# Sandwich-normalised decay-scan mixer followed by a top-2 gated expert layer

A Trainium2 kernel in raw Bass, and a series of changes to it. Each change is traced through the code, then its result is given.

The kernel normalises eight batches of 512 tokens, mixes them with a shift and a decay scan, and routes each token to two of eight experts whose rows are gathered through DRAM in 71 tiles of 128. All compute engines walk one slot loop, `slots()`, with t from -32 to 75, and each engine does its own share of batch work and tile work per slot. ScalarE takes each tile's result out of PSUM in `take_y`, GpSimd scatters it to `pair_rows` in `send_y`, and SP reads the rows back in five groups of batches. In the tail, VectorE sums each token's pair and takes statistics, GpSimd computes the inverse deviation in `one_over_sd`, ScalarE normalises in `normalise4`, and the result is added to `x` and written out. Semaphores with running counts, such as `d["m"]`, `d["scaled"]`, `d["inv"]` and `d["nm"]`, order these steps within VectorE and across engines.

## The inputs

The reference program's inputs, by name, type and shape:

~~~text
L0_attn_x: float32 [8, 512, 128]
L0_attn_W_in: float32 [128, 128]
L0_attn_b_in: float32 [128]
L0_attn_W_out: float32 [128, 128]
L0_attn_b_out: float32 [128]
L0_attn_decay: float32 []
L0_attn_mix: float32 []
L0_ffn_gate_kernel: float32 [128, 8]
L0_ffn_w0: float32 [8, 128, 512]
L0_ffn_w1: float32 [8, 128, 512]
L0_ffn_wo: float32 [8, 512, 128]
~~~

## The kernel

This version passes the check below. Parts that the changes do not touch are left out, as marked.

~~~python
from contextlib import ExitStack
import concourse.bass as bass
from concourse import mybir
F32 = mybir.dt.float32
F32R = mybir.dt.float32r
BF16 = mybir.dt.bfloat16
I32 = mybir.dt.int32
U32 = mybir.dt.uint32
ALU = mybir.AluOpType
ACT = mybir.ActivationFunctionType
AX = mybir.AxisListType
P = 128
B, S, D = 8, 512, 128
E, F, K = 8, 512, 2
T = B * S
G = S // P
FC = F // P
EPS = 1e-5
REGION = T + P
ROW = D + 2
TILES = T * K // P + E - 1
SPARE = TILES - T * K // P
NO_PAIR = 2 * K * T
WCOLS = E * F
W_CHUNKS = WCOLS // D
BIAS_ROWS = 96
STEP = 8
PHASES = B - 1
FULL_TILES = STEP * (PHASES - 1)
LAST_TILES = TILES - FULL_TILES
OLD_TILES = FULL_TILES + STEP + E - 1
ROUNDS = range(-4, PHASES - 1)
RING = 16
Y_SLOTS = 4
PAIRS = 4
ROOT1, ROOT2, ROOT3 = 5, 4, 3
W_SPLITS = 8
GROUPS = ((0, 1), (1, 3), (3, 5), (5, 7), (7, 8))
def sandwich_kernel(nc, x_in, w_in_in, b_in_in, w_out_in, b_out_in, decay_in, mix_in,
                    gate_in, w0_in, w1_in, wo_in, out):
    ctx = ExitStack()
    with ctx:
        def sb(name, shape, dt=F32):
            return ctx.enter_context(nc.sbuf_tensor("sb_" + name, shape, dt))
        def sem(name):
            return ctx.enter_context(nc.semaphore(name))
        def pair(name, shape, dt=F32):
            return [sb(f"{name}{n}", shape, dt) for n in range(2)]
        expert_rows = nc.dram_tensor("expert_rows", [E * REGION + SPARE * P, ROW], F32)
        pair_rows = nc.dram_tensor("pair_rows", [T * K, D], F32)
# ... lines 51 to 140 left out
        def pairs_of(first, end):
            if first in (5, 6):
                return early[:, (first - 5) * pair_cols:(end - 5) * pair_cols]
            at = 4 * F + min(first, 5) * pair_cols
            return w_raw[:, at:at + (end - first) * pair_cols]
        def pair_tile(n, k):
            at = (n % G * K + k) * D
            return pairs_in[n // G][:, at:at + D]
# ... lines 149 to 152 left out
        bank = [ctx.enter_context(nc.psum_tensor(f"bank{n}", [P, 512], F32)) for n in range(8)]
        p_xeT, p_l1, p_l2, p_gatedT = bank[:4]
        p_y = bank[4:6]
        p_wT = bank[5]
        def p_first(b):
            return bank[4] if b in (1, 3) else bank[6]
        def p_second(b):
            return bank[5] if b == 1 else bank[7]
        def before_in(bank_of, b):
            return max([n for n in range(b) if bank_of(n) is bank_of(b)], default=-1)
        s_x = [sem(f"x_in{n}") for n in range(5)]
        s_small, s_bias_in = sem("small_in"), sem("bias_in")
        s_w_in = [sem("w0_in"), sem("w1_in"), sem("wo_in")]
        s_w_hi, s_w0_lo, s_w1_lo = sem("w_hi"), sem("w0_lo"), sem("w1_lo")
        s_pool_const, s_pool_step, s_const = sem("pool_const"), sem("pool_step"), sem("const")
        s_wT_ps, s_wT = sem("wT_ps"), sem("wT")
        s_apart = sem("waited_apart")
        names_a = ("stats1 mv1 sd1 rs1 xn1 xn1T_ps shifted mixed hidden_ps hidden states attn_ps "
                   "nm1 nm3 stats2 mv2 sd2 rs2 x1 nm2 stats3 mv3 sd3 rs3 xn2 "
                   "xn2T_ps xn2T gate_ps gap top8 choice choice_f onehot taken total "
                   "rank_ps rank place4 place count late1 late2 late3 late_rs1 late_rs2 late_rs3")
        a = {n: sem("a_" + n) for n in names_a.split()}
        s_sent = [sem("rows_sent_even"), sem("rows_sent_odd")]
        s_spare, s_pads = sem("spare_rows"), sem("pads")
        s_b, s_table = sem("table_step"), sem("table")
        names_c = "xeT_ps x_hi x_lo l1_ps l2_ps silu gated gatedT_ps gatedT y_ps y not_first y_pair"
        c = {n: sem("c_" + n) for n in names_c.split()}
        s_rows_in = [sem(f"tile_in{n}") for n in range(RING)]
        s_y_sent = [sem(f"y_sent{n}") for n in range(Y_SLOTS)]
        names_d = "out_end m stats mv scaled sd inv rs nm normed out x1"
        d = {n: sem("d_" + n) for n in names_d.split()}
        s_exp, s_weight = sem("exp"), sem("weight")
        s_pairs_in = [sem(f"pairs_in{n}") for n in range(len(GROUPS))]
        s_out = sem("out_written")
        def wait(eng, s, value):
            if value > 0:
                eng.wait_ge(s, value)
        def wait_apart(eng, s, value):
            eng.wait_ge(s, value).then_inc(s_apart, 1)
        def sent_by(b):
            return 16 * K * G * (b // 2 + 1)
        def tiles_of_phase(p):
            first = STEP * (p - 1)
            return range(first, first + STEP if p < PHASES else TILES)
        def w_split(n):
            size = 2 * W_CHUNKS // W_SPLITS
            return n * size, size
        def subtract_hi(eng, first, size):
            span = slice(first, first + size)
            return eng.tensor_tensor(w_parts[:, span, 1, :], w_raw_chunks[:, span],
                                     w_parts[:, span, 0, :].bitcast(F32), ALU.subtract)
        def x_tile(b, j):
            return x[:, b * G + j, :]
        def sums(n):
            return pair_tile(n, 0)
        def normed_of(first, end):
            return pairs_of(first, end).rearrange("p (n k d) -> p n k d", k=K, d=D)[:, :, 0, :]
        def slots():
            for t in range(STEP * ROUNDS[0], TILES + 5):
                yield t // STEP, t % STEP, t
        def is_tile(t):
            return 0 <= t < TILES
        def is_batch(b):
            return 0 <= b < B
        block = ctx.enter_context(nc.Block())
        @block.sync
        def _(sp):
            tokens = x_in.rearrange("b (j p) d -> p (b j) d", p=P)
            def load_x(n, first, end):
                sp.dma_start(x[:, first * G:end * G],
                             tokens[:, first * G:end * G]).then_inc(s_x[n], 16)
            def load_w(n, w):
                sp.dma_start(w_raw[:, n * WCOLS:(n + 1) * WCOLS].rearrange(
                    "p (e f) -> p e f", e=E), w.rearrange("e d f -> d e f")
                             ).then_inc(s_w_in[n], 16)
            load_x(0, 0, 1)
            sp.dma_start(gate[:], gate_in).then_inc(s_small, 16)
            sp.dma_start(b_rows[:], b_out_in.rearrange("(o n) -> o n", o=1).broadcast_to(
                [BIAS_ROWS, D])).then_inc(s_bias_in, 16)
            load_x(1, 1, 2)
            sp.wait_ge(s_small, 16 * 6)
            load_w(0, w0_in)
            load_x(2, 2, 3)
            load_x(3, 3, 4)
            load_w(1, w1_in)
            load_x(4, 4, B)
            sp.dma_start(w_raw[:, 2 * WCOLS:].rearrange("p (e c n) -> p e c n", e=E, c=FC),
                         wo_in.rearrange("e (c p) n -> p e c n", p=P)).then_inc(s_w_in[2], 16)
            def load_tile(t):
                first = sp.value_load(tile_row_i[0:1, t:t + 1], min_val=0,
                                      max_val=E * REGION + (SPARE - 1) * P)
                sp.dma_start(taken_rows[:, t % RING, :],
                             expert_rows[bass.ds(first, P), :]).then_inc(s_rows_in[t % RING], 16)
            for p in range(1, PHASES + 1):
                if p == PHASES:
                    sp.wait_ge(a["count"], B)
                    for e in range(E):
                        first = sp.value_load(pad_start_i[0:1, e:e + 1], min_val=e * REGION,
                                              max_val=e * REGION + T)
                        sp.dma_start(expert_rows[bass.ds(first, P), :],
                                     pad_row[:]).then_inc(s_pads, 16)
                sp.wait_ge(s_table, p)
                sp.wait_ge(s_sent[p % 2], sent_by(p))
                sp.wait_ge(s_sent[1 - p % 2], sent_by(p - 1))
                if p == PHASES:
                    sp.wait_ge(s_pads, 16 * E)
                    sp.wait_ge(s_spare, 16 * SPARE)
                for t in tiles_of_phase(p):
                    wait(sp, c["y_pair"], (t - RING) // PAIRS + 1)
                    load_tile(t)
            def wait_sent(tiles):
                for n in range(Y_SLOTS):
                    sp.wait_ge(s_y_sent[n], 16 * len(range(n, tiles, Y_SLOTS)))
            wait_sent(OLD_TILES)
            pairs = pair_rows[:].rearrange("(b p n) d -> p b (n d)", b=B, p=P)
            for g, (first, end) in enumerate(GROUPS):
                if end == B:
                    wait_sent(TILES)
                sp.dma_start(pairs_of(first, end).rearrange("p (b n) -> p b n", b=end - first),
                             pairs[:, first:end]).then_inc(s_pairs_in[g], 16)
            results = out.rearrange("b (j p) d -> p b j d", p=P)
            for g, (first, end) in enumerate(GROUPS):
                if g < len(GROUPS) - 1:
                    sp.wait_ge(d["out"], g + 1)
                else:
                    sp.wait_ge(d["out_end"], 1)
                sp.dma_start(results[:, first:end],
                             x[:, first * G:end * G].rearrange("p (b j) d -> p b j d", j=G)
                             ).then_inc(s_out, 16)
            sp.wait_ge(s_out, 16 * len(GROUPS))
        @block.gpsimd
        def _(pool):
            pool.memset(ident[:], 0.0)
            pool.memset(before_b[:], 1.0)
            pool.memset(ones_f[:], 1.0)
            pool.memset(ones_b[:], 1.0)
            pool.memset(pad_row[:], 0.0).then_inc(s_pool_step, 1)
            pool.wait_ge(s_pool_step, 1)
            pool.affine_select(out=ident[:], in_=ident[:], compare_op=ALU.not_equal, fill=1.0,
                               base=0, pattern=[[-1, P]], channel_multiplier=1)
            pool.affine_select(out=before_b[:], in_=before_b[:], compare_op=ALU.is_gt, fill=0.0,
                               base=0, pattern=[[1, P]], channel_multiplier=-1)
            pool.memset(pad_row[:, D:D + 1], float(NO_PAIR))
            pool.iota(expert_i[:], pattern=[[1, E]], base=0, channel_multiplier=0)
            pool.iota(token2_i[:].rearrange("p (b j) -> p b j", b=B),
# ... lines 298 to 301 left out
            for n in range(SPARE):
                first = E * REGION + n * P
                pool.dma_start(expert_rows[first:first + P, :], pad_row[:]).then_inc(s_spare, 16)
            def late_power(k, late, b, mv, sd, rs):
                pool.wait_ge(a[f"mv{k}"], b + 1)
                pool.tensor_tensor(sd[:], mv[:, :, 1], eps[:].broadcast_to([P, G]),
                                   ALU.add).then_inc(a[f"late{k}"], 1)
                pool.wait_ge(a[f"late{k}"], late + 1)
                pool.tensor_tensor(rs[:], sd[:], minus_half[:].broadcast_to([P, G]),
                                   ALU.pow).then_inc(a[f"late_rs{k}"], 1)
            def send_row(b, n):
# ... lines 313 to 321 left out
            def send_y(t):
                if not is_tile(t):
                    return
                slot, group = t % Y_SLOTS, t // PAIRS
                wait_apart(pool, c["y_pair"], group + 1)
                wait_apart(pool, c["y"], t + 1)
                pool.indirect_dma_start(
                    pair_rows[:, :],
                    bass.IndirectOffsetOnAxis(
                        ap=y_pair[group % 2][:, t % PAIRS:t % PAIRS + 1], axis=0),
                    y_rows[slot][:], None, bounds_check=T * K - 1,
                    oob_is_err=False).then_inc(s_y_sent[slot], 16)
            def a_slot(k, s):
                b1, b2, sent = k + 4, k + 3, k + 2
                if k == -4 and s == 4:
                    for n in range(W_SPLITS // 2):
                        pool.wait_ge(s_w_hi, n + 1)
                        first, size = w_split(n)
                        subtract_hi(pool, first, size // 2)
                        subtract_hi(pool, first + size // 2, size // 2).then_inc(s_w0_lo, 1)
                if s == 0:
                    send_row(sent, 0)
                elif s == 1:
                    if is_batch(b2) and b2 >= ROOT3:
                        late_power(3, b2 - ROOT3, b2, mv3[b2 % 2], sd3[b2 % 2], rs3[b2 % 2])
                    send_row(sent, 1)
                elif s == 2:
                    send_row(sent, 2)
                    send_row(sent, 3)
                elif s == 3:
                    send_row(sent, 4)
                    b = b1 + 1
                    if is_batch(b) and b >= ROOT1:
                        late_power(1, b - ROOT1, b, mv1[b % 2], sd1[b % 2], rs1[b % 2])
                elif s == 4:
                    send_row(sent, 5)
                    send_row(sent, 6)
                elif s == 5:
                    send_row(sent, 7)
                elif s == 7:
                    if is_batch(b1) and b1 >= ROOT2:
                        late_power(2, b1 - ROOT2, b1, mv2[b1 % 2], sd2[b1 % 2], rs2[b1 % 2])
            def one_over_sd(g, first, end):
                pool.wait_ge(d["scaled"], g + 1)
                pool.tensor_tensor(
                    sd4[:, first * G:end * G], scaled_var[:, first * G:end * G],
                    eps[:].broadcast_to([P, (end - first) * G]), ALU.add).then_inc(d["sd"], 1)
                pool.wait_ge(d["sd"], g + 1)
                pool.tensor_tensor(
                    inv4[:, first * G:end * G], sd4[:, first * G:end * G],
                    minus_half[:].broadcast_to([P, (end - first) * G]),
                    ALU.pow).then_inc(d["inv"], 1)
            for k, s, t in slots():
                send_y(t - 4)
                a_slot(k, s)
                if t == OLD_TILES + 8:
                    one_over_sd(0, *GROUPS[0])
            for g, (first, end) in enumerate(GROUPS[:-1]):
                one_over_sd(g + 1, *GROUPS[g + 1])
                pool.wait_ge(d["normed"], g + 1)
                pool.tensor_tensor(x[:, first * G:end * G], x[:, first * G:end * G],
                                   normed_of(first, end), ALU.add).then_inc(d["out"], 1)
        @block.scalar
        def _(act):
            for to, of in ((decay, decay_in), (mix, mix_in)):
                act.dma_start(to[:], of.rearrange("(o n) -> o n", o=1).broadcast_to(
                    [P, 1])).then_inc(s_small, 16)
            act.dma_start(w_in[:], w_in_in).then_inc(s_small, 16)
            act.dma_start(w_out[:], w_out_in).then_inc(s_small, 16)
            act.dma_start(b_in[:], b_in_in.rearrange("(p o) -> p o", o=1)).then_inc(s_small, 16)
            act.wait_ge(s_const, 1)
            def root(k, b, mv, sd):
                act.wait_ge(a[f"mv{k}"], b + 1)
                act.activation(sd[b % 2][:], mv[b % 2][:, :, 1], ACT.Sqrt,
                               bias=eps[:]).then_inc(a[f"sd{k}"], 1)
            def normalise1(b, first, end):
                if first == 0:
                    act.wait_ge(a["nm1"], b + 1)
                for j in range(first, end):
                    last = act.activation(xn1[:, j, :], x_tile(b, j), ACT.Identity,
                                          scale=rs1[b % 2][:, j:j + 1],
                                          bias=nm1[b % 2][:, j:j + 1])
                if end == G:
                    last.then_inc(a["xn1"], 1)
            def shift(b):
                if b == 0:
                    act.wait_ge(s_const, 2)
                act.wait_ge(a["xn1T_ps"], b + 1)
                act.activation(shifted[:, 1:S], p_first(b)[:, 0:S - 1], ACT.Copy,
                               scale=one_minus_mix[:]).then_inc(a["shifted"], 1)
            def relu(b):
                act.wait_ge(a["hidden_ps"], b + 1)
                act.activation(hidden, p_first(b)[:], ACT.Relu,
                               bias=b_in[:]).then_inc(a["hidden"], 1)
            def normalise3(b, first, end):
                n = b % 2
                if first == 0:
                    if b >= 2:
                        act.wait_ge(s_sent[n], sent_by(b - 2))
                    act.activation(row[n][:, :, D], token2_f[:, b * G:(b + 1) * G], ACT.Copy)
                    act.wait_ge(a["nm3"], b + 1)
                for j in range(first, end):
                    last = act.activation(row[n][:, j, 0:D], x_tile(b, j), ACT.Identity,
                                          scale=rs3[n][:, j:j + 1], bias=nm3[n][:, j:j + 1])
                if end == G:
                    last.then_inc(a["xn2"], 1)
            def turned(b):
                act.wait_ge(a["xn2T_ps"], b + 1)
                act.activation(xn2T, p_second(b)[:], ACT.Copy).then_inc(a["xn2T"], 1)
            def round_w(n):
                first, size = w_split(n)
                if n % (W_SPLITS // 2) == 0:
                    act.wait_ge(s_w_in[n // (W_SPLITS // 2)], 16)
                act.activation(w_parts[:, first:first + size, 0, :],
                               w_raw_chunks[:, first:first + size],
                               ACT.Copy).then_inc(s_w_hi, 1)
            def a_slot(k, s, part):
                b1, b2 = k + 4, k + 3
                if part == 0:
                    if s == 2 and is_batch(b1):
                        shift(b1)
                    elif s == 4 and is_batch(b1):
                        relu(b1)
                    elif s == 5 and is_batch(b2):
                        turned(b2)
                    elif s == 6 and is_batch(b1 + 1):
                        normalise1(b1 + 1, 1, 2)
                elif part == 1:
                    if s == 3 and is_batch(b2):
                        normalise3(b2, 0, 1)
                    elif s == 4 and is_batch(b2) and b2 >= ROOT3:
                        normalise3(b2, 3, 4)
                    elif s == 6 and is_batch(b1 + 1):
                        normalise1(b1 + 1, 2, 3)
                else:
                    if s == 1 and 0 <= b2 < ROOT3:
                        root(3, b2, mv3, sd3)
                    elif s == 3 and is_batch(b2):
                        normalise3(b2, 1, G if b2 < ROOT3 else 3)
                    elif s == 4 and b1 + 1 < ROOT1:
                        root(1, b1 + 1, mv1, sd1)
                    elif s == 5 and is_batch(b1 + 1):
                        normalise1(b1 + 1, 0, 1)
                    elif s == 6 and is_batch(b1 + 1):
                        normalise1(b1 + 1, 3, 4)
                    elif s == 7 and 0 <= b1 < ROOT2:
                        root(2, b1, mv2, sd2)
                    if k == -4 and s == 4:
                        round_w(0)
                        round_w(1)
                    elif k == -4 and s == 5:
                        round_w(2)
                    elif k == -4 and s == 7:
                        round_w(3)
                    elif k == -3 and s == 5:
                        round_w(4)
                        round_w(5)
                    elif k == -3 and s == 7:
                        round_w(6)
                    elif k == -2 and s == 5:
                        round_w(7)
                    elif k == -1 and s == 7:
                        act.activation(unused[:], eps[:], ACT.Silu)
            def first_part(t):
                if is_tile(t):
                    act.wait_ge(c["xeT_ps"], t + 1)
                    act.activation(x_hi[t % 2][:], p_xeT[:, 0:P], ACT.Copy).then_inc(c["x_hi"], 1)
            def gate_curve(t):
                if is_tile(t):
                    act.wait_ge(c["l1_ps"], t + 1)
                    act.activation(silu[t % 2][:], p_l1[:], ACT.Silu).then_inc(c["silu"], 1)
            def gated_turned(t):
                if is_tile(t):
                    act.wait_ge(c["gatedT_ps"], t + 1)
                    act.activation(gatedT[t % 2][:], p_gatedT[:],
                                   ACT.Copy).then_inc(c["gatedT"], 1)
            def take_y(t):
                if is_tile(t):
                    act.wait_ge(c["y_ps"], t + 1)
                    wait(act, s_y_sent[t % Y_SLOTS], 16 * (t // Y_SLOTS))
                    act.activation(y_rows[t % Y_SLOTS][:], p_y[t % 2][:, 0:D],
                                   ACT.Copy).then_inc(c["y"], 1)
            def normalise4(g, first, end):
                act.wait_ge(d["nm"], g + 1)
                for n in range(first * G, end * G):
                    last = act.activation(sums(n), sums(n), ACT.Identity,
                                          scale=rs4[:, n:n + 1], bias=nm4[:, n:n + 1])
                last.then_inc(d["normed"], 1)
            root(1, 0, mv1, sd1)
            normalise1(0, 0, G)
            for k, s, t in slots():
                first_part(t)
                take_y(t - 4)
                if t == OLD_TILES - 4:
                    act.wait_ge(a["gap"], B)
                    act.activation(weight[:, 1, :], logit_gap[:], ACT.Tanh,
                                   scale=0.5).then_inc(s_exp, 1)
                elif t == TILES + 2:
                    normalise4(0, *GROUPS[0])
# ... lines 521 to 529 left out
        def _(dve):
# ... lines 531 to 538 left out
            def constants():
                dve.wait_ge(s_pool_const, 1)
                dve.tensor_copy(expert_f[:], expert_i[:])
                dve.tensor_scalar(region_f[:], expert_i[:], float(REGION), None, ALU.mult)
                dve.tensor_copy(token2_f[:], token2_i[:])
                dve.tensor_copy(tile_f[:], tile_i[:])
                dve.wait_ge(s_small, 16 * 6)
                dve.tensor_scalar(one_minus_mix[:], mix[:], -1.0, 1.0, ALU.mult,
                                  ALU.add).then_inc(s_const, 1)
                dve.tensor_scalar(decay_row[:].rearrange("p (j n) -> p j n", j=G),
                                  ones_f[:, None, :].broadcast_to([P, G, P]), decay[:], None,
                                  ALU.mult)
                dve.wait_ge(s_wT_ps, 1)
                dve.tensor_copy(w_inT[:], p_wT[:, 0:D])
                dve.tensor_copy(w_outT[:], p_wT[:, D:2 * D]).then_inc(s_wT, 1)
            def split_bias():
                dve.wait_ge(s_bias_in, 16)
                dve.tensor_copy(b_part[0][:], b_rows[:]).then_inc(s_const, 1)
                dve.wait_ge(s_const, 3)
                dve.tensor_tensor(b_rest[:], b_rows[:], b_part[0][:],
                                  ALU.subtract).then_inc(s_const, 1)
                dve.wait_ge(s_const, 4)
                dve.tensor_copy(b_part[1][:], b_rest[:]).then_inc(s_const, 1)
                dve.wait_ge(s_const, 5)
                dve.tensor_tensor(b_rest2[:], b_rest[:], b_part[1][:],
                                  ALU.subtract).then_inc(s_const, 1)
                dve.wait_ge(s_const, 6)
                dve.tensor_copy(b_part[2][:], b_rest2[:]).then_inc(s_const, 1)
                dve.wait_ge(s_const, 7)
                for n in range(3):
                    last = dve.tensor_copy(b_parts[32 * n:32 * n + 1, :],
                                           b_part[n][32 * n:32 * n + 1, :])
                last.then_inc(s_const, 1)
            def mean_var(k, b, mv, of):
                wait_apart(dve, a[f"stats{k}"], b + 1)
                for j in range(G):
                    last = dve.bn_aggr(mv[b % 2][:, j, :], of[b % 2][:, j, :])
                last.then_inc(a[f"mv{k}"], 1)
            def inverse(k, b, root_last, sd, rs):
                if b < root_last:
                    dve.wait_ge(a[f"sd{k}"], b + 1)
                    dve.reciprocal(rs[b % 2][:], sd[b % 2][:]).then_inc(a[f"rs{k}"], 1)
                    dve.wait_ge(a[f"rs{k}"], b + 1)
                else:
                    dve.wait_ge(a[f"late_rs{k}"], b - root_last + 1)
            def minus_mean_over_sd(nm, b, mv, rs):
                return dve.scalar_tensor_tensor(out=nm, in0=mv[b % 2][:, :, 0], scalar=-1.0,
                                                in1=rs[b % 2][:], op0=ALU.mult, op1=ALU.mult)
            def sums1(b):
                if b < len(s_x):
                    dve.wait_ge(s_x[b], 16)
                for j in range(G):
                    last = dve.bn_stats(stats1[b % 2][:, j, :], x_tile(b, j))
                last.then_inc(a["stats1"], 1)
            def offset1(b):
                inverse(1, b, ROOT1, sd1, rs1)
                minus_mean_over_sd(nm1[b % 2][:], b, mv1, rs1).then_inc(a["nm1"], 1)
            def mix_rows(b):
                dve.wait_ge(a["shifted"], b + 1)
                dve.scalar_tensor_tensor(out=mixed, in0=p_first(b)[:], scalar=mix[:],
                                         in1=shifted, op0=ALU.mult,
                                         op1=ALU.add).then_inc(a["mixed"], 1)
            def scan(b):
                if b == 0:
                    split_bias()
                dve.wait_ge(a["hidden"], b + 1)
                dve.tensor_tensor_scan(states, decay_row[:], hidden, 0.0, ALU.mult,
                                       ALU.add).then_inc(a["states"], 1)
            def sums2(b):
                wait_apart(dve, a["attn_ps"], b + 1)
                for j in range(G):
                    last = dve.bn_stats(stats2[b % 2][:, j, :],
                                        p_first(b)[:, j * D:(j + 1) * D])
                last.then_inc(a["stats2"], 1)
            def residual(b):
                inverse(2, b, ROOT2, sd2, rs2)
                for j in range(G):
                    last = dve.scalar_tensor_tensor(
                        out=x_tile(b, j), in0=p_first(b)[:, j * D:(j + 1) * D],
                        scalar=rs2[b % 2][:, j:j + 1], in1=x_tile(b, j), op0=ALU.mult,
                        op1=ALU.add)
                last.then_inc(a["x1"], 1)
                minus_mean_over_sd(nm2[:, b * G:(b + 1) * G], b, mv2, rs2).then_inc(a["nm2"], 1)
            def add_nm2(b):
                if b == 0:
                    dve.wait_ge(a["nm2"], B)
                    dve.wait_ge(a["xn2"], B)
                dve.tensor_tensor(x[:, b * G:(b + 1) * G], x[:, b * G:(b + 1) * G],
                                  nm2[:, b * G:(b + 1) * G, None].broadcast_to([P, G, D]),
                                  ALU.add).then_inc(d["x1"], 1)
            def sums3(b):
                wait_apart(dve, a["x1"], b + 1)
                for j in range(G):
                    last = dve.bn_stats(stats3[b % 2][:, j, :], x_tile(b, j))
                last.then_inc(a["stats3"], 1)
            def offset3(b):
                inverse(3, b, ROOT3, sd3, rs3)
                minus_mean_over_sd(nm3[b % 2][:], b, mv3, rs3).then_inc(a["nm3"], 1)
            def logits(b):
                return p_second(b)[:, 0:G * E].rearrange("p (j e) -> p j e", j=G)
            def top(b):
                n = b % 2
# ... lines 641 to 697 left out
            def signal(ins):
                steps[0] += 1
                ins.then_inc(s_b, 1)
                return steps[0]
# ... lines 702 to 713 left out
            def expert_ends(p):
                dve.wait_ge(s_b, done["avail"])
                done["ends"] = signal(dve.tensor_tensor_scan(
                    ends[:, 1:], ones_f[:, 0:E], avail[:], 0.0, ALU.mult, ALU.add))
# ... lines 718 to 782 left out
            def last_ends():
                dve.wait_ge(s_b, done["skip"])
                done["skip"] = signal(dve.tensor_scalar(
                    skip16[:, E - 1:E], skip16[:, E - 1:E], float(-E * REGION), None, ALU.add))
                done["ends"] = signal(dve.tensor_tensor_scan(
                    ends16[:], ones_f[:, 0:2 * E], avail16[:], 0.0, ALU.mult, ALU.add))
# ... lines 789 to 909 left out
            def rest_part(t):
                if is_tile(t):
                    dve.wait_ge(c["x_hi"], t + 1)
                    dve.tensor_tensor(x_lo[t % 2][:], p_xeT[:, 0:P], x_hi[t % 2][:].bitcast(F32),
                                      ALU.subtract).then_inc(c["x_lo"], 1)
            def times_gate_curve(t):
                if is_tile(t):
                    dve.wait_ge(c["silu"], t + 1)
                    dve.wait_ge(c["l2_ps"], t + 1)
                    dve.tensor_tensor(gated[t % 2][:], p_l2[:], silu[t % 2][:],
                                      ALU.mult).then_inc(c["gated"], 1)
            def pairs_of_tiles(t):
                if not is_tile(t) or (t % PAIRS != PAIRS - 1 and t != TILES - 1):
# ... lines 923 to 934 left out
            def weights():
                dve.wait_ge(s_exp, 1)
                dve.tensor_scalar(weight[:, 0, :], weight[:, 1, :], -0.5, 0.5, ALU.mult,
                                  ALU.add).then_inc(s_weight, 1)
                dve.tensor_scalar(half1[:], weight[:, 1, :], 0.5, 0.5, ALU.mult,
                                  ALU.add).then_inc(s_weight, 1)
                dve.wait_ge(s_weight, 2)
                dve.reciprocal(denom[:], weight[:, 0, :]).then_inc(s_weight, 1)
                dve.tensor_tensor(weight0_square[:], weight[:, 0, :], weight[:, 0, :],
                                  ALU.mult).then_inc(s_weight, 1)
                dve.wait_ge(s_weight, 3)
                dve.tensor_tensor(weight[:, 1, :], half1[:], denom[:],
                                  ALU.mult).then_inc(s_weight, 1)
                dve.wait_ge(s_weight, 5)
            def sum_pairs(g, first, end):
                dve.wait_ge(s_pairs_in[g], 16)
                for n in range(first * G, end * G):
                    last = dve.scalar_tensor_tensor(
                        out=sums(n), in0=pair_tile(n, 1),
                        scalar=weight[:, 1, n:n + 1], in1=sums(n), op0=ALU.mult, op1=ALU.add)
                last.then_inc(d["m"], 1)
            def stats_of(g, first, end):
                dve.wait_ge(d["m"], g + 1)
                for n in range(first * G, end * G):
                    last = dve.bn_stats(stats4[:, n, :], sums(n))
                last.then_inc(d["stats"], 1)
            def aggregate(g, first, end):
                dve.wait_ge(d["stats"], g + 1)
                for n in range(first * G, end * G):
                    last = dve.bn_aggr(mv4[:, n, :], stats4[:, n, :])
                last.then_inc(d["mv"], 1)
            def scaled(g, first, end):
                dve.wait_ge(d["mv"], g + 1)
                dve.tensor_tensor(scaled_var[:, first * G:end * G], mv4[:, first * G:end * G, 1],
                                  weight0_square[:, first * G:end * G],
                                  ALU.mult).then_inc(d["scaled"], 1)
            def scale(g, first, end):
                dve.wait_ge(d["inv"], g + 1)
                dve.tensor_tensor(rs4[:, first * G:end * G], inv4[:, first * G:end * G],
                                  weight[:, 0, first * G:end * G], ALU.mult).then_inc(d["rs"], 1)
            def offset(g, first, end):
                dve.wait_ge(d["rs"], g + 1)
                dve.scalar_tensor_tensor(out=nm4[:, first * G:end * G],
                                         in0=mv4[:, first * G:end * G, 0], scalar=-1.0,
                                         in1=rs4[:, first * G:end * G], op0=ALU.mult,
                                         op1=ALU.mult).then_inc(d["nm"], 1)
            sums1(0)
            mean_var(1, 0, mv1, stats1)
            offset1(0)
            constants()
            for k, s, t in slots():
                rest_part(t)
                if k in ROUNDS:
                    a_slot(k, s, 0)
                times_gate_curve(t - 1)
                pairs_of_tiles(t)
                if k in ROUNDS:
                    a_slot(k, s, 1)
                if t == OLD_TILES - 2:
                    weights()
                elif t == OLD_TILES + 6:
                    sum_pairs(0, *GROUPS[0])
                elif t == OLD_TILES + 7:
                    stats_of(0, *GROUPS[0])
                    aggregate(0, *GROUPS[0])
                    scaled(0, *GROUPS[0])
                if t >= FULL_TILES + 4 and t % 2 == 0 and is_batch((t - FULL_TILES) // 2 - 2):
                    add_nm2((t - FULL_TILES) // 2 - 2)
            for g in range(1, len(GROUPS) + 1):
                now, before = (g, *GROUPS[g % len(GROUPS)]), (g - 1, *GROUPS[g - 1])
                if g < len(GROUPS):
                    sum_pairs(*now)
                if g < len(GROUPS):
                    stats_of(*now)
                if g:
                    scale(*before)
                if g < len(GROUPS):
                    aggregate(*now)
                if g:
                    offset(*before)
                if g < len(GROUPS):
                    scaled(*now)
            first, end = GROUPS[-1]
            dve.wait_ge(d["normed"], len(GROUPS))
            dve.tensor_tensor(x[:, first * G:end * G], x[:, first * G:end * G],
                              normed_of(first, end), ALU.add).then_inc(d["out_end"], 1)
        @block.tensor
        def _(pe):
            pe.wait_ge(s_pool_const, 1)
            pe.wait_ge(s_small, 16 * 6)
            pe.transpose(p_wT[:, 0:D], w_in[:], ident[:])
            pe.transpose(p_wT[:, D:2 * D], w_out[:], ident[:]).then_inc(s_wT_ps, 1)
            def turn1(b):
                pe.wait_ge(a["xn1"], b + 1)
                wait(pe, a["x1"], before_in(p_first, b) + 1)
                for j in range(G):
                    last = pe.transpose(p_first(b)[:, j * P:(j + 1) * P], xn1[:, j, :], ident[:])
                last.then_inc(a["xn1T_ps"], 1)
            def times_w_in(b):
                if b == 0:
                    pe.wait_ge(s_wT, 1)
                pe.wait_ge(a["mixed"], b + 1)
                pe.matmul(p_first(b)[:], w_inT[:], mixed, start=True,
                          stop=True).then_inc(a["hidden_ps"], 1)
            def times_w_out(b):
                if b == 0:
                    pe.wait_ge(s_const, 8)
                pe.wait_ge(a["states"], b + 1)
                pe.matmul(p_first(b)[:], ones_b[0:BIAS_ROWS, :],
                          b_parts[:, None, :].broadcast_to([BIAS_ROWS, G, D]), start=True,
                          stop=False)
                for j in range(G):
                    last = pe.matmul(p_first(b)[:, j * D:(j + 1) * D],
                                     states[:, j * P:(j + 1) * P], w_outT[:], start=False,
                                     stop=(j == G - 1))
                last.then_inc(a["attn_ps"], 1)
            def turn2(b):
                pe.wait_ge(a["xn2"], b + 1)
                wait(pe, a["count"], before_in(p_second, b) + 1)
                for j in range(G):
                    last = pe.transpose(p_second(b)[:, j * P:(j + 1) * P], row[b % 2][:, j, 0:D],
                                        ident[:])
                last.then_inc(a["xn2T_ps"], 1)
            def times_gate(b):
                pe.wait_ge(a["xn2T"], b + 1)
                for j in range(G):
                    last = pe.matmul(p_second(b)[:, j * E:(j + 1) * E],
                                     xn2T[:, j * P:(j + 1) * P], gate[:], start=True, stop=True)
                last.then_inc(a["gate_ps"], 1)
            def ranks(b):
                n, p_rank = b % 2, p_second(b)
                pe.wait_ge(a["total"], b + 1)
                pe.matmul(p_rank[:, G * E:(G + 1) * E], ones_b[:], taken[1 - n][:, G, :],
# ... lines 1068 to 1078 left out
            def a_slot(k, s, part):
                b1, b2 = k + 4, k + 3
                if part == 0:
                    if s == 5 and is_batch(b1) and k >= 0:
                        times_w_out(b1)
                    elif s == 7 and is_batch(b2):
                        ranks(b2)
                else:
                    if s == 1 and is_batch(b1):
                        turn1(b1)
                    elif s == 3 and is_batch(b1):
                        times_w_in(b1)
                    elif s == 4 and is_batch(b2):
                        turn2(b2)
                    elif s == 5 and is_batch(b2):
                        times_gate(b2)
                    if s == 5 and is_batch(b1) and k < 0:
                        times_w_out(b1)
            def turn_tile(t):
                if is_tile(t):
                    pe.wait_ge(s_rows_in[t % RING], 16 * (t // RING + 1))
                    pe.transpose(p_xeT[:, 0:P], taken_rows[:, t % RING, 0:D],
                                 ident[:]).then_inc(c["xeT_ps"], 1)
            def layer(to, x_hi, x_lo, first_chunk):
                w_hi, w_lo = (w_parts[:, bass.ds(first_chunk, FC), part, :] for part in (0, 1))
                pe.matmul(to, x_hi, w_hi, start=True, stop=False)
                pe.matmul(to, x_lo, w_hi, start=False, stop=False)
                return pe.matmul(to, x_hi, w_lo, start=False, stop=True)
# ... lines 1107 to 1135 left out
            def last_layer(t):
                if not is_tile(t):
                    return
                if t == 0:
                    pe.wait_ge(s_w_in[2], 16)
                    pe.wait_ge(a["x1"], 4)
                elif t == 1:
                    pe.wait_ge(a["count"], 2)
# ... lines 1144 to 1161 left out
_INS = ["L0_attn_x", "L0_attn_W_in", "L0_attn_b_in", "L0_attn_W_out", "L0_attn_b_out",
        "L0_attn_decay", "L0_attn_mix", "L0_ffn_gate_kernel", "L0_ffn_w0", "L0_ffn_w1",
        "L0_ffn_wo"]
def kernel(**inputs):
# ... lines 1166 to 1171 left out
    for name in _INS:
        array = np.ascontiguousarray(inputs[name]).reshape(np.shape(inputs[name]) or (1,))
        arrays["in_" + name] = array
        args.append(nc.dram_tensor("in_" + name, array.shape, _mybir.dt.from_np(array.dtype),
                                   kind="ExternalInput").ap())
    out = nc.dram_tensor("out_dram", (B, S, D), F32, kind="ExternalOutput").ap()
# ... lines 1178 to 1181 left out
~~~

## The check

Each version is built for the chip and then run in the instruction-level simulator with its race detector on. The run must end, and the outputs must be finite and agree with the reference within bounds. A version can fail by a data race (a PSUM bank conflict among them), a semaphore race, a deadlock, NaN or inf, wrong values, a read of memory that it has not written, or a refusal by the build. The simulator fills memory that was never written with NaN and refuses most reads of bytes that still belong to an earlier tile.

## Change 1, to the kernel above

~~~diff
--- before.py
+++ after.py
@@ -179,11 +179,11 @@
         c = {n: sem("c_" + n) for n in names_c.split()}
         s_rows_in = [sem(f"tile_in{n}") for n in range(RING)]
         s_y_sent = [sem(f"y_sent{n}") for n in range(Y_SLOTS)]
-        names_d = "out_end m stats mv scaled sd inv rs nm normed out x1"
+        names_d = "out_end m stats mv scaled sd inv rs nm normed x1"
         d = {n: sem("d_" + n) for n in names_d.split()}
         s_exp, s_weight = sem("exp"), sem("weight")
         s_pairs_in = [sem(f"pairs_in{n}") for n in range(len(GROUPS))]
-        s_out = sem("out_written")
+        s_base, s_added, s_out = sem("x_written"), sem("out_added"), sem("out_written")
         def wait(eng, s, value):
             if value > 0:
                 eng.wait_ge(s, value)
@@ -263,6 +263,11 @@
             def wait_sent(tiles):
                 for n in range(Y_SLOTS):
                     sp.wait_ge(s_y_sent[n], 16 * len(range(n, tiles, Y_SLOTS)))
+            results = out.rearrange("b (j p) d -> p (b j) d", p=P)
+            for first, end in GROUPS[:-1]:
+                sp.wait_ge(d["x1"], end)
+                sp.dma_start(results[:, first * G:end * G],
+                             x[:, first * G:end * G]).then_inc(s_base, 16)
             wait_sent(OLD_TILES)
             pairs = pair_rows[:].rearrange("(b p n) d -> p b (n d)", b=B, p=P)
             for g, (first, end) in enumerate(GROUPS):
@@ -270,16 +275,12 @@
                     wait_sent(TILES)
                 sp.dma_start(pairs_of(first, end).rearrange("p (b n) -> p b n", b=end - first),
                              pairs[:, first:end]).then_inc(s_pairs_in[g], 16)
-            results = out.rearrange("b (j p) d -> p b j d", p=P)
-            for g, (first, end) in enumerate(GROUPS):
-                if g < len(GROUPS) - 1:
-                    sp.wait_ge(d["out"], g + 1)
-                else:
-                    sp.wait_ge(d["out_end"], 1)
-                sp.dma_start(results[:, first:end],
-                             x[:, first * G:end * G].rearrange("p (b j) d -> p b j d", j=G)
-                             ).then_inc(s_out, 16)
-            sp.wait_ge(s_out, 16 * len(GROUPS))
+            first, end = GROUPS[-1]
+            sp.wait_ge(d["out_end"], 1)
+            sp.dma_start(results[:, first * G:end * G],
+                         x[:, first * G:end * G]).then_inc(s_out, 16)
+            sp.wait_ge(s_added, 16 * len(GROUPS[:-1]))
+            sp.wait_ge(s_out, 16)
         @block.gpsimd
         def _(pool):
             pool.memset(ident[:], 0.0)
@@ -374,13 +375,20 @@
             for k, s, t in slots():
                 send_y(t - 4)
                 a_slot(k, s)
-                if t == OLD_TILES + 8:
+                if t == OLD_TILES + 7:
                     one_over_sd(0, *GROUPS[0])
-            for g, (first, end) in enumerate(GROUPS[:-1]):
-                one_over_sd(g + 1, *GROUPS[g + 1])
+                elif t == OLD_TILES + 9:
+                    one_over_sd(1, *GROUPS[1])
+            def add_normed(g, first, end):
+                pool.wait_ge(s_base, 16 * len(GROUPS[:-1]))
                 pool.wait_ge(d["normed"], g + 1)
-                pool.tensor_tensor(x[:, first * G:end * G], x[:, first * G:end * G],
-                                   normed_of(first, end), ALU.add).then_inc(d["out"], 1)
+                pool.dma_start(out.rearrange("b (j p) d -> p (b j) d", p=P)[
+                    :, first * G:end * G], normed_of(first, end),
+                               accum_op=ALU.add).then_inc(s_added, 16)
+            for g in range(2, len(GROUPS)):
+                one_over_sd(g, *GROUPS[g])
+                add_normed(g - 2, *GROUPS[g - 2])
+            add_normed(len(GROUPS) - 2, *GROUPS[-2])
         @block.scalar
         def _(act):
             for to, of in ((decay, decay_in), (mix, mix_in)):
@@ -992,28 +1000,32 @@
                     a_slot(k, s, 1)
                 if t == OLD_TILES - 2:
                     weights()
+                elif t == OLD_TILES + 5:
+                    sum_pairs(0, *GROUPS[0])
                 elif t == OLD_TILES + 6:
-                    sum_pairs(0, *GROUPS[0])
-                elif t == OLD_TILES + 7:
                     stats_of(0, *GROUPS[0])
                     aggregate(0, *GROUPS[0])
                     scaled(0, *GROUPS[0])
+                elif t == OLD_TILES + 7:
+                    sum_pairs(1, *GROUPS[1])
+                elif t == OLD_TILES + 8:
+                    stats_of(1, *GROUPS[1])
+                    scale(0, *GROUPS[0])
+                    aggregate(1, *GROUPS[1])
+                    offset(0, *GROUPS[0])
+                    scaled(1, *GROUPS[1])
                 if t >= FULL_TILES + 4 and t % 2 == 0 and is_batch((t - FULL_TILES) // 2 - 2):
                     add_nm2((t - FULL_TILES) // 2 - 2)
-            for g in range(1, len(GROUPS) + 1):
-                now, before = (g, *GROUPS[g % len(GROUPS)]), (g - 1, *GROUPS[g - 1])
-                if g < len(GROUPS):
-                    sum_pairs(*now)
-                if g < len(GROUPS):
-                    stats_of(*now)
-                if g:
-                    scale(*before)
-                if g < len(GROUPS):
-                    aggregate(*now)
-                if g:
-                    offset(*before)
-                if g < len(GROUPS):
-                    scaled(*now)
+            for g in range(2, len(GROUPS)):
+                now, before = (g, *GROUPS[g]), (g - 1, *GROUPS[g - 1])
+                sum_pairs(*now)
+                stats_of(*now)
+                scale(*before)
+                aggregate(*now)
+                offset(*before)
+                scaled(*now)
+            scale(len(GROUPS) - 1, *GROUPS[-1])
+            offset(len(GROUPS) - 1, *GROUPS[-1])
             first, end = GROUPS[-1]
             dve.wait_ge(d["normed"], len(GROUPS))
             dve.tensor_tensor(x[:, first * G:end * G], x[:, first * G:end * G],
~~~

The change writes x for every group but the last to `out` early, has GpSimd add the normalised sums by accumulating DMAs, and moves group 1's tail work into the slots. Two things are to be checked: whether all base writes counted on `s_base` land before `add_normed` accumulates into their rows, and whether every wait on `d["scaled"]` and `d["inv"]` is met by work the other engine can reach.

SP's loop over `GROUPS[:-1]` issues four DMAs, behind `sp.wait_ge(d["x1"], end)` with end 1, 3, 5 and 7. `add_nm2(b)` runs on VectorE in slot 52 + 2b and adds 1, so batch 6 is ready in slot 64, and VectorE's closing add touches only batch 7. Each DMA adds 16 to `s_base`, and `add_normed` waits for `16 * len(GROUPS[:-1])` = 64, the full sum. All base rows have landed, as the Trainium skill's DMA page requires before an accumulate on the same bytes.

With `OLD_TILES` 63, VectorE runs `scaled(0, ...)` in slot 69, `sum_pairs(1, ...)` in 70, and `scale(0, ...)` before `scaled(1, ...)` in 71. GpSimd runs `one_over_sd` for groups 0 and 1 in slots 70 and 72. The loads of groups 0 and 1 need tiles 0 to 62, sent by slot 66, so the counts alternate: scaled 1, inv 1, scaled 2, inv 2.

After the slots, VectorE's pass g waits for inv count g and then gives scaled count g + 1, which `one_over_sd(g, ...)` wants. The `add_normed(g - 2, ...)` in between needs `offset(g - 2, ...)`, already issued one pass earlier. The last group's load needs all 71 tiles; `d["nm"]` 1 from slot 71 lets ScalarE pass `normalise4(0, ...)` in slot 73 and reach `take_y(70)`, so `send_y(70)` goes out in slot 74. Every wait is reachable.

Verdict: it passes the check.

Result: the version passed the check.

## Change 2, to the kernel above

~~~diff
--- before.py
+++ after.py
@@ -998,22 +998,32 @@
                     stats_of(0, *GROUPS[0])
                     aggregate(0, *GROUPS[0])
                     scaled(0, *GROUPS[0])
+                elif t == OLD_TILES + 7:
+                    sum_pairs(1, *GROUPS[1])
+                elif t == OLD_TILES + 8:
+                    stats_of(1, *GROUPS[1])
+                    scale(0, *GROUPS[0])
+                    aggregate(1, *GROUPS[1])
+                    offset(0, *GROUPS[0])
+                    scaled(1, *GROUPS[1])
                 if t >= FULL_TILES + 4 and t % 2 == 0 and is_batch((t - FULL_TILES) // 2 - 2):
                     add_nm2((t - FULL_TILES) // 2 - 2)
-            for g in range(1, len(GROUPS) + 1):
-                now, before = (g, *GROUPS[g % len(GROUPS)]), (g - 1, *GROUPS[g - 1])
-                if g < len(GROUPS):
-                    sum_pairs(*now)
-                if g < len(GROUPS):
-                    stats_of(*now)
-                if g:
-                    scale(*before)
-                if g < len(GROUPS):
-                    aggregate(*now)
-                if g:
-                    offset(*before)
-                if g < len(GROUPS):
-                    scaled(*now)
+            for g in (2, 3):
+                now, before = (g, *GROUPS[g]), (g - 1, *GROUPS[g - 1])
+                sum_pairs(*now)
+                stats_of(*now)
+                scale(*before)
+                aggregate(*now)
+                offset(*before)
+                scaled(*now)
+            scale(3, *GROUPS[3])
+            offset(3, *GROUPS[3])
+            sum_pairs(4, *GROUPS[4])
+            stats_of(4, *GROUPS[4])
+            aggregate(4, *GROUPS[4])
+            scaled(4, *GROUPS[4])
+            scale(4, *GROUPS[4])
+            offset(4, *GROUPS[4])
             first, end = GROUPS[-1]
             dve.wait_ge(d["normed"], len(GROUPS))
             dve.tensor_tensor(x[:, first * G:end * G], x[:, first * G:end * G],
~~~

The change adds `elif` branches that place group 1's tail work at `OLD_TILES + 7` and `OLD_TILES + 8`, and writes out the order of the remaining groups after the loop. Two things are to be checked: whether `sum_pairs(1, ...)` runs before `stats_of(1, ...)` waits on `d["m"]`, and whether GpSimd's unchanged `one_over_sd` order supplies each `d["inv"]` count that `scale` waits for.

With `OLD_TILES` 63, the chain already has a branch `elif t == OLD_TILES + 7`, which runs `stats_of(0, ...)`, `aggregate` and `scaled` in slot 70. The added branch with the same condition follows it, so it is never taken and `sum_pairs(1, ...)` is never issued. In slot 71 the branch for `OLD_TILES + 8` issues `stats_of(1, ...)`, which waits for `d["m"]` at 2. Only `sum_pairs(0, ...)`, in slot 69, has counted, and the next call, `sum_pairs` of group 2, is queued behind this wait on VectorE.

`scale(0, ...)` and `offset(0, ...)` are behind it too, so `d["nm"]` stays 0. ScalarE stops in slot 73 in `normalise4(0, ...)`, ahead of `take_y(70)` in slot 74. GpSimd's `send_y(70)` then finds `c["y"]` one short, and SP's `wait_sent(TILES)` has 17 of 18 sends on `s_y_sent[2]`. VectorE waits for a count that only its own queued work can give, and ScalarE, GpSimd and SP stand behind it.

GpSimd's order is not at fault: `one_over_sd(0, ...)` in slot 71 has its `d["scaled"]` count from slot 70 and gives `d["inv"]` 1. Its calls for groups 1 to 4 come after the slot loop, which it cannot leave.

Verdict: it deadlocks.

Result: the version deadlocked.

~~~text
DeadlockException: Deadlock detected!
simulate(): machine quiescent with 21 timeline(s) still parked — deadlock:
  core 0 I-10912: parked on SemWait { wait: SyncWait { sync_type: semaphore, id: 97, ant_name: Some("barrier_Pool_Activation_PE_DVE_SP_release"), wait_mode: sem_ge_imm, wait_value: Some(1), wait_reg: None }, receive_overhead_ns: 12 }
  core 0 I-1259: parked on SemWait { wait: SyncWait { sync_type: semaphore, id: 202, ant_name: Some("y_sent2"), wait_mode: sem_ge_imm, wait_value: Some(288), wait_reg: None }, receive_overhead_ns: 0 }
  core 0 I-1911: parked on SemWait { wait: SyncWait { sync_type: semaphore, id: 181, ant_name: Some("c_y"), wait_mode: sem_ge_imm, wait_value: Some(71), wait_reg: None }, receive_overhead_ns: 8 }
[cut]
~~~

## Change 3, on top of change 1

~~~diff
--- before.py
+++ after.py
@@ -377,18 +377,20 @@
                 a_slot(k, s)
                 if t == OLD_TILES + 7:
                     one_over_sd(0, *GROUPS[0])
-                elif t == OLD_TILES + 9:
-                    one_over_sd(1, *GROUPS[1])
             def add_normed(g, first, end):
                 pool.wait_ge(s_base, 16 * len(GROUPS[:-1]))
                 pool.wait_ge(d["normed"], g + 1)
                 pool.dma_start(out.rearrange("b (j p) d -> p (b j) d", p=P)[
                     :, first * G:end * G], normed_of(first, end),
                                accum_op=ALU.add).then_inc(s_added, 16)
-            for g in range(2, len(GROUPS)):
-                one_over_sd(g, *GROUPS[g])
-                add_normed(g - 2, *GROUPS[g - 2])
-            add_normed(len(GROUPS) - 2, *GROUPS[-2])
+            one_over_sd(1, *GROUPS[1])
+            one_over_sd(2, *GROUPS[2])
+            add_normed(0, *GROUPS[0])
+            one_over_sd(3, *GROUPS[3])
+            add_normed(1, *GROUPS[1])
+            add_normed(2, *GROUPS[2])
+            one_over_sd(4, *GROUPS[4])
+            add_normed(3, *GROUPS[3])
         @block.scalar
         def _(act):
             for to, of in ((decay, decay_in), (mix, mix_in)):
@@ -1016,7 +1018,7 @@
                     scaled(1, *GROUPS[1])
                 if t >= FULL_TILES + 4 and t % 2 == 0 and is_batch((t - FULL_TILES) // 2 - 2):
                     add_nm2((t - FULL_TILES) // 2 - 2)
-            for g in range(2, len(GROUPS)):
+            for g in (2, 3):
                 now, before = (g, *GROUPS[g]), (g - 1, *GROUPS[g - 1])
                 sum_pairs(*now)
                 stats_of(*now)
@@ -1024,8 +1026,14 @@
                 aggregate(*now)
                 offset(*before)
                 scaled(*now)
-            scale(len(GROUPS) - 1, *GROUPS[-1])
-            offset(len(GROUPS) - 1, *GROUPS[-1])
+            scale(3, *GROUPS[3])
+            offset(3, *GROUPS[3])
+            sum_pairs(4, *GROUPS[4])
+            stats_of(4, *GROUPS[4])
+            aggregate(4, *GROUPS[4])
+            scaled(4, *GROUPS[4])
+            scale(4, *GROUPS[4])
+            offset(4, *GROUPS[4])
             first, end = GROUPS[-1]
             dve.wait_ge(d["normed"], len(GROUPS))
             dve.tensor_tensor(x[:, first * G:end * G], x[:, first * G:end * G],
~~~

The change moves GpSimd's `one_over_sd(1, ...)` after its slot loop, reorders its later calls, and makes VectorE finish group 3's `scale` and `offset` before starting group 4. Two things are to be checked: whether GpSimd and VectorE can meet each other's `d["scaled"]` and `d["inv"]` waits in these orders, and whether each `add_normed` wait on `d["normed"]` depends only on work not queued behind it.

VectorE issues `scaled(0, ...)` in slot 69 and `scale(0, ...)`, `offset(0, ...)` and `scaled(1, ...)` in slot 71; GpSimd's `one_over_sd(0, ...)` in slot 70 supplies inv 1. `d["nm"]` 1 lets ScalarE pass `normalise4(0, ...)` in slot 73 and reach `take_y(70)`, so GpSimd can issue `send_y(70)` and leave its loop. `one_over_sd(1, ...)` has scaled 2 and gives inv 2. VectorE's passes 2 and 3 wait for inv 2 and 3 and give scaled 3 and 4, which `one_over_sd` of groups 2 and 3 want. `scale(3, ...)` waits for inv 4. `sum_pairs(4, ...)` needs all 71 tiles sent, which GpSimd's loop did. Then scaled 5 gives inv 5.

`add_normed(0, ...)` needs normed 1, from `offset(0, ...)` in slot 71. `add_normed(1, ...)` and `add_normed(2, ...)` need `offset(1, ...)` and `offset(2, ...)`, which VectorE issues before `scaled(2, ...)` and `scaled(3, ...)`, counts GpSimd has already used. `add_normed(3, ...)` needs `offset(3, ...)`, ahead of `sum_pairs(4, ...)` and needing no later count from GpSimd than inv 4. None waits on work queued behind it.

Verdict: it passes the check.

Result: the version passed the check.

## Change 4, on top of change 3

~~~diff
--- before.py
+++ after.py
@@ -1002,9 +1002,9 @@
                     a_slot(k, s, 1)
                 if t == OLD_TILES - 2:
                     weights()
-                elif t == OLD_TILES + 5:
+                elif t == OLD_TILES + 6:
                     sum_pairs(0, *GROUPS[0])
-                elif t == OLD_TILES + 6:
+                elif t == OLD_TILES + 7:
                     stats_of(0, *GROUPS[0])
                     aggregate(0, *GROUPS[0])
                     scaled(0, *GROUPS[0])
~~~

The change moves VectorE's `sum_pairs(0, ...)` to slot `OLD_TILES + 6` and group 0's statistics to slot `OLD_TILES + 7`. Two things are to be checked: whether every group's `sum_pairs` runs before the `stats_of` that waits for its count on `d["m"]`, and whether `d["scaled"]` for group 0 can be reached while GpSimd waits in `one_over_sd(0, ...)`.

After the diff, VectorE's chain reads `OLD_TILES + 6` for `sum_pairs(0, ...)`, `OLD_TILES + 7` for `stats_of(0, ...)`, and then `OLD_TILES + 7` once more for `sum_pairs(1, ...)`. In slot 70 the earlier of the two equal conditions is taken, so `sum_pairs(1, ...)` is never issued. Slot 71 issues `stats_of(1, ...)`, which waits for `d["m"]` at 2 with a count of 1. The remaining calls, for groups 2 to 4, follow the slot loop on the same queue, behind this wait.

`offset(0, ...)` is behind it as well, so `d["nm"]` is 0. ScalarE's `normalise4(0, ...)` in slot 73 waits for 1 and holds back `take_y(70)` of slot 74. GpSimd therefore stands in slot 74 in `send_y(70)`, which needs one more count on `c["y"]`. SP, in `wait_sent(TILES)`, sees 17 of 18 sends on `s_y_sent[2]` and never loads the last group. No engine is left that could raise `d["m"]`.

Group 0's `d["scaled"]` is reachable: its load needs tiles 0 to 62, sent by slot 66, and `scaled(0, ...)` in slot 70 serves `one_over_sd(0, ...)` in GpSimd's slot 70.

Verdict: it deadlocks.

Result: the version deadlocked.

~~~text
DeadlockException: Deadlock detected!
simulate(): machine quiescent with 21 timeline(s) still parked — deadlock:
  core 0 I-10917: parked on SemWait { wait: SyncWait { sync_type: semaphore, id: 97, ant_name: Some("barrier_Pool_Activation_PE_DVE_SP_release"), wait_mode: sem_ge_imm, wait_value: Some(1), wait_reg: None }, receive_overhead_ns: 12 }
  core 0 I-1267: parked on SemWait { wait: SyncWait { sync_type: semaphore, id: 202, ant_name: Some("y_sent2"), wait_mode: sem_ge_imm, wait_value: Some(288), wait_reg: None }, receive_overhead_ns: 0 }
  core 0 I-1912: parked on SemWait { wait: SyncWait { sync_type: semaphore, id: 181, ant_name: Some("c_y"), wait_mode: sem_ge_imm, wait_value: Some(71), wait_reg: None }, receive_overhead_ns: 8 }
[cut]
~~~

## Change 5, on top of change 3

~~~diff
--- before.py
+++ after.py
@@ -1008,32 +1008,22 @@
                     stats_of(0, *GROUPS[0])
                     aggregate(0, *GROUPS[0])
                     scaled(0, *GROUPS[0])
-                elif t == OLD_TILES + 7:
-                    sum_pairs(1, *GROUPS[1])
-                elif t == OLD_TILES + 8:
-                    stats_of(1, *GROUPS[1])
-                    scale(0, *GROUPS[0])
-                    aggregate(1, *GROUPS[1])
-                    offset(0, *GROUPS[0])
-                    scaled(1, *GROUPS[1])
                 if t >= FULL_TILES + 4 and t % 2 == 0 and is_batch((t - FULL_TILES) // 2 - 2):
                     add_nm2((t - FULL_TILES) // 2 - 2)
-            for g in (2, 3):
-                now, before = (g, *GROUPS[g]), (g - 1, *GROUPS[g - 1])
-                sum_pairs(*now)
-                stats_of(*now)
-                scale(*before)
-                aggregate(*now)
-                offset(*before)
-                scaled(*now)
-            scale(3, *GROUPS[3])
-            offset(3, *GROUPS[3])
-            sum_pairs(4, *GROUPS[4])
-            stats_of(4, *GROUPS[4])
-            aggregate(4, *GROUPS[4])
-            scaled(4, *GROUPS[4])
-            scale(4, *GROUPS[4])
-            offset(4, *GROUPS[4])
+            for g in range(1, len(GROUPS) + 1):
+                now, before = (g, *GROUPS[g % len(GROUPS)]), (g - 1, *GROUPS[g - 1])
+                if g < len(GROUPS):
+                    sum_pairs(*now)
+                if g < len(GROUPS):
+                    stats_of(*now)
+                if g:
+                    scale(*before)
+                if g < len(GROUPS):
+                    aggregate(*now)
+                if g:
+                    offset(*before)
+                if g < len(GROUPS):
+                    scaled(*now)
             first, end = GROUPS[-1]
             dve.wait_ge(d["normed"], len(GROUPS))
             dve.tensor_tensor(x[:, first * G:end * G], x[:, first * G:end * G],
~~~

The change takes group 1's work out of VectorE's slot loop and restores one loop after it that interleaves each group with the one before. Two things are to be checked: whether `scale` gets each `d["inv"]` count from GpSimd's order, where `one_over_sd(4, ...)` follows `add_normed(2, ...)`, and whether each group from 1 to 4 goes through every step exactly once, with the `g == len(GROUPS)` pass finishing the last.

GpSimd runs `one_over_sd(0, ...)` in slot 70 on the scaled count that VectorE gives in slot 69. VectorE's pass g = 1 then finds inv 1 and issues `offset(0, ...)` and `scaled(1, ...)`. `d["nm"]` 1 releases ScalarE's `normalise4(0, ...)` in slot 73, then `take_y(70)` and `send_y(70)`, and GpSimd leaves its loop. `one_over_sd` of groups 1, 2 and 3 wants scaled 2, 3 and 4, given by passes 1, 2 and 3, which wait for inv 1, 2 and 3. Pass 4 needs all 71 tiles, which that loop sent, and inv 4, issued before `add_normed(1, ...)`. `add_normed(2, ...)` needs `offset(2, ...)`, from pass 3, so `one_over_sd(4, ...)` is reached; pass 4 gives scaled 5 and pass 5 takes inv 5.

In passes 1 to 4 `sum_pairs`, `stats_of`, `aggregate` and `scaled` run for group g, and in passes 1 to 5 `scale` and `offset` run for group g - 1. With group 0's first steps in slots 68 and 69, `d["m"]` counts to 5. At g = 5 `GROUPS[g % len(GROUPS)]` wraps to group 0, but every use of `now` is under `if g < len(GROUPS):`. Each step runs once per group.

Verdict: it passes the check.

Result: the version passed the check.
